# A change to a kernel

A Trainium2 kernel in raw Bass. Each change is traced through the code before it is run; then its result is given, and at the end why.

## The inputs

From the reference program:

~~~python
kernel_name = 'mk_prb_d2_jaxref_r4_6f8ba7'
~~~

The reference program's inputs, by name, type and shape:

~~~text
L0_attn_x: float32 [8, 512, 256]
L0_attn_Wq: float32 [256, 1024]
L0_attn_Wk: float32 [256, 1024]
L0_attn_Wv: float32 [256, 512]
L0_attn_Wa: float32 [256, 8]
L0_attn_Wb: float32 [256, 8]
L0_attn_Wg: float32 [256, 512]
L0_attn_Wo: float32 [512, 256]
L0_attn_A_log: float32 [8]
L0_attn_dt_bias: float32 [8]
L0_attn_conv_q: float32 [1024, 4]
L0_attn_conv_k: float32 [1024, 4]
L0_attn_conv_v: float32 [512, 4]
L0_attn_o_norm_w: float32 [64]
L0_ffn_q_nw: float32 [255, 256]
L0_ffn_q_nb: float32 [255]
L0_ffn_q_w1: float32 [256, 256, 16]
L0_ffn_q_b1: float32 [256, 16]
L0_ffn_q_w2: float32 [256, 16, 256]
L0_ffn_q_b2: float32 [256, 256]
L0_ffn_k_nw: float32 [255, 256]
L0_ffn_k_nb: float32 [255]
L0_ffn_k_w1: float32 [256, 256, 16]
L0_ffn_k_b1: float32 [256, 16]
L0_ffn_k_w2: float32 [256, 16, 256]
L0_ffn_k_b2: float32 [256, 256]
L0_ffn_v_nw: float32 [255, 256]
L0_ffn_v_nb: float32 [255]
L0_ffn_v_w1: float32 [256, 256, 16]
L0_ffn_v_b1: float32 [256, 16]
L0_ffn_v_w2: float32 [256, 16, 256]
L0_ffn_v_b2: float32 [256, 256]
L0_ffn_f_nw: float32 [255, 256]
L0_ffn_f_nb: float32 [255]
L0_ffn_f_w1: float32 [256, 256, 16]
L0_ffn_f_b1: float32 [256, 16]
L0_ffn_f_w2: float32 [256, 16, 256]
L0_ffn_f_b2: float32 [256, 256]
L1_attn_Wq: float32 [256, 256]
L1_attn_Wk: float32 [256, 256]
L1_attn_Wv: float32 [256, 256]
L1_attn_Wo: float32 [256, 256]
L1_ffn_attn_norm_w: float32 [256]
L1_ffn_ffn_norm_w: float32 [256]
L1_ffn_wq: float32 [256, 256]
L1_ffn_wk: float32 [64, 256]
L1_ffn_wv: float32 [64, 256]
L1_ffn_wo: float32 [256, 256]
L1_ffn_gate_w: float32 [8, 256]
L1_ffn_expert_w: float32 [8, 256, 256]
~~~

## The kernel

This version passes the check below. Parts that the changes do not touch are left out, as marked.

~~~python
import numpy as np
import concourse.bass as bass
from concourse import mybir
from concourse.alu_op_type import AluOpType as ALU
from contextlib import ExitStack
F32 = mybir.dt.float32
BF16 = mybir.dt.bfloat16
I32 = mybir.dt.int32
U32 = mybir.dt.uint32
ACT = mybir.ActivationFunctionType
AX = mybir.AxisListType
ds = bass.ds
P = 128
N_BATCH, SEQ, DIM = 8, 512, 256
TOKENS = N_BATCH * SEQ
TILES = TOKENS // P
TPB = SEQ // P
# ... lines 18 to 36 left out
def rows(ap, b):
    return ap[ds(b * SEQ, SEQ), :].rearrange("(t p) d -> p t d", p=P)
def cols(ap, b):
    return ap[:, :, ds(b * SEQ, SEQ)].rearrange("c p n -> p c n")
class Kernel:
    def __init__(self, nc, ctx, dram):
        self.nc, self.ctx, self.dram = nc, ctx, dram
        self.open = None
        self.psum = ctx.enter_context(nc.psum_tensor("banks", [P, 8, 512], F32))
        self.bank = [self.psum[:, b, :] for b in range(8)]
        self.over = self.sem("stage_over")
        self.weights = self.sem("weights_loaded")
# ... lines 49 to 51 left out
        self.on_tensor, self.on_vector, self.on_scalar, self.on_gpsimd = (self.sems("side_" + n) for n in ("tensor", "vector", "scalar", "gpsimd"))
    def sem(self, name):
        return self.ctx.enter_context(self.nc.semaphore(name))
    def sems(self, name, n=2):
        return [self.sem(f"{name}_{k}") for k in range(n)]
    def keep(self, name, shape, dt=F32):
        return self.ctx.enter_context(self.nc.sbuf_tensor("c_" + name, shape, dt))
    def scoped(self):
        if self.open is not None:
            self.open.close()
        self.open = ExitStack()
        return self.beside()
    def beside(self):
        return lambda name, shape, dt=F32: self.open.enter_context(self.nc.sbuf_tensor("s_" + name, shape, dt))
    def stage(self):
        self.stages += 1
        return self.stages - 1
class Constants:
    LOADS = 14
    END = LOADS * 16
    def __init__(self, g):
        self.g, keep = g, g.keep
        self.n = g.stage()
        g.ident, g.upper, g.ones = (keep(n, [P, P]) for n in ("ident", "upper", "ones"))
        g.mask = keep("mask", [P, 7, 2, P], U32)
        g.tok = keep("tok", [P, TILES])
        g.seg = keep("seg", [P, 4, 2, 64], I32)
        g.lvw, g.iota, g.iota128 = keep("lvw", [P, 256]), keep("iota", [P, 64]), keep("iota128", [P, 64])
# ... lines 80 to 86 stand in the diff
    def sync(self, e):
        g, D = self.g, self.g.dram
        for t, n in ((g.ident, "ident"), (g.upper, "upper"), (g.ones, "ones"), (g.mask, "mask"), (g.wab, "wab"), (g.tok, "tok"), (g.negm_f, "negm"), (g.negl, "negl")):
            e.dma_start(t[:], D[n]).then_inc(self.g.weights, 16)
        for t, n in ((g.lvw, "lvw"), (g.iota, "iota"), (g.iota128, "iota128"), (g.dtb, "L0_attn_dt_bias"), (g.alog, "L0_attn_A_log"), (g.onw, "L0_attn_o_norm_w")):
            e.dma_start(t[:], D[n][None, :].broadcast_to((P, D[n].shape[0]))).then_inc(self.g.weights, 16)
        e.wait_ge(self.g.weights, self.END)
        e.sem_inc(g.over, 1)
# ... lines 95 to 106 stand in the diff
    def scalar(self, e):
        e.sem_inc(self.g.over, 1)
    def gpsimd(self, e):
        e.sem_inc(self.g.over, 1)
class Norms:
    V, T, S = 29, 5, 5
    def __init__(self, g):
        self.g = g
        self.n = g.stage()
        own = g.scoped()
        two = lambda name, shape: [own(f"{name}_{k}", shape) for k in range(2)]
        self.x, self.xn, self.xf = (two(n, [P, TPB, DIM]) for n in ("x_in", "xn_rows", "xf_rows"))
        self.xnT, self.xfT = (two(n, [P, KC, SEQ]) for n in ("xn_cols", "xf_cols"))
        self.stat, self.stat2 = (two(n, [P, TPB, 6]) for n in ("stat", "stat2"))
        self.mv, self.mv2 = (two(n, [P, TPB, 2]) for n in ("mv", "mv2"))
        self.rs = two("rs", [P, TPB, 4])
        self.ab = two("ab", [P, TPB, 2 * HEADS])
        self.x_in, self.rows_out, self.cols_out, self.ab_out = g.loaded[0], g.stored[0], g.stored[1], g.stored[2]
        self.on_vector, self.on_tensor, self.on_scalar = g.on_vector, g.on_tensor, g.on_scalar
    def sync_side(self, e, k, i):
        g, D, b = self.g, self.g.dram, 2 * i + k
        v, s = self.V * i, self.S * i
        if i:
            e.wait_ge(self.on_vector[k], v - self.V + 13)
        e.dma_start(self.x[k][:], rows(D["x"], b)).then_inc(self.x_in[k], 16)
        yield
        e.wait_ge(self.on_vector[k], v + 26)
        e.dma_start(rows(D["xf"], b), self.xf[k][:]).then_inc(self.rows_out[k], 16)
# ... lines 135 to 153 left out
        g, bk = self.g, self.g.bank[4 * k:4 * k + 4]
# ... lines 155 to 210 left out
        g, bk, rs = self.g, self.g.bank[4 * k:4 * k + 4], self.rs[k]
# ... lines 212 to 234 left out
    def tensor_side(self, e, k, i):
        g, bk = self.g, self.g.bank[4 * k:4 * k + 4]
        me, v, s = self.on_tensor[k], self.V * i, self.S * i
        e.wait_ge(self.on_vector[k], v + 13)
        for c in range(KC):
            for t in range(TPB):
                ins = e.transpose(bk[c][:, t * P:(t + 1) * P], self.xn[k][:, t, c * P:(c + 1) * P], g.ident[:])
# ... lines 242 to 244 left out
        for c in range(KC):
            for t in range(TPB):
                ins = e.transpose(bk[2 + c][:, t * P:(t + 1) * P], self.xf[k][:, t, c * P:(c + 1) * P], g.ident[:])
# ... lines 248 to 268 left out
class Decays:
    def __init__(self, g):
# ... lines 271 to 277 left out
        self.ab_in, self.kinds_out = g.sem("decays_ab_loaded"), g.sem("decays_kinds_stored")
        self.logits, self.on_scalar, self.sums, self.made = (g.sem("decays_" + n) for n in ("logits", "scalar", "sums", "kinds_made"))
# ... lines 280 to 289 left out
    def vector(self, e):
        g, z, m, az, sp, gg, out, N, bk = self.g, self.z, self.m, self.az, self.sp, self.gg, self.out, self.N, self.g.bank
        a_in = self.ab[:, :, :, 0, :].rearrange("p b t h -> p (b t) h")
        v3 = lambda t: t[:].rearrange("p (n h) -> p n h", h=HEADS)
        bc = lambda t: t[:, None, :].broadcast_to((P, N // HEADS, HEADS))
# ... lines 295 to 342 left out
    def tensor(self, e):
        g, N, bk = self.g, self.N, self.g.bank
        e.wait_ge(g.over, 5 * self.n)
        e.wait_ge(self.logits, 6)
        e.matmul(bk[0][:, 0:N], g.upper[:], self.gg[:], start=True, stop=True)
        e.matmul(bk[1][:, 0:N], g.ones[:], self.gg[:], start=True, stop=True).then_inc(self.sums, 1)
# ... lines 349 to 353 left out
class Delta:
# ... lines 355 to 359 left out
    def __init__(self, g, routes):
# ... lines 361 to 366 left out
        self.xT = sb("d_xT", [P, KC, SEQ])
        two = lambda n, shape: [sb(f"d_{n}{j}", shape) for j in range(2)]
        self.kd, self.kq, self.sgw = two("kinds", [P, KINDS, TPB, H]), two("kq", [P, H, 2, SEQ]), two("gate", [P, TPB, 256])
        self.kdec, self.v = two("kdec", [P, TPB, H, P]), two("v", [P, TPB, H, 64])
        self.vT = sb("d_vT", [P, 2, SEQ])
        self.square, self.sums = sb("d_square", [P, 2, H, P]), sb("d_sums", [P, 2, TPB * H])
        self.norm, self.inv2, self.eq = sb("d_norm", [P, TPB * H]), sb("d_inv2", [P, TPB * H]), two("eq", [P, TPB * H])
        self.E, self.M, self.X, self.W = (two(n, [P, H, P]) for n in ("E", "M", "X", "W"))
        self.Dm = [sb(f"d_DD{j}", [P, H, P]) for j in range(4)]
        self.Pf = [sb(f"d_Pf{j}", [P, H, P]) for j in range(4)]
        self.S, self.R, self.U, self.T1 = (sb(n, [P, H, 64]) for n in ("d_S", "d_R", "d_U", "d_T1"))
        self.o, self.o2 = sb("d_o", [P, TPB, H, 64]), sb("d_o2", [P, TPB, H, 64])
        self.ss = sb("d_ss", [P, TPB * H])
        sem = lambda n: g.sem("delta_" + n)
        self.xT_in, self.og_out = sem("xT_loaded"), sem("og_stored")
        self.kd_in = g.sems("delta_kinds_loaded")
        self.projected, self.gated, self.v_turned, self.k_turned, self.q_turned = (sem(n) for n in ("projected", "gated", "v_turned", "k_turned", "q_turned"))
        self.tap0, self.silu, self.gate_made, self.v_made, self.norm_root = (sem(n) for n in ("tap0", "silu", "gate_made", "v_made", "norm_root"))
        self.tap, self.scaled, self.kdec_made = (sem(n) for n in ("tap", "scaled", "kdec_made"))
        self.k_squared, self.q_squared, self.v_scaled, self.gate_weighted = (sem(n) for n in ("k_squared", "q_squared", "v_scaled", "gate_weighted"))
        self.G, self.E_made, self.KQ, self.M_made, self.D_made, self.ones_set, self.MT = (sem(n) for n in ("G", "E_made", "KQ", "M_made", "D_made", "ones_set", "MT"))
        self.AX, self.W_made, self.XAX, self.X_made, self.WP, self.P_made = (sem(n) for n in ("AX", "W_made", "XAX", "X_made", "WP", "P_made"))
        self.P_begun, self.X_turned, self.P_copied = (sem(n) for n in ("P_begun", "X_turned", "P_copied"))
        self.S_zero, self.QS, self.Uh, self.O1, self.stepped = (sem(n) for n in ("S_zero", "QS", "Uh", "O1", "stepped"))
        self.o_squared, self.o_normed, self.o_root, self.o_gated = (sem(n) for n in ("o_squared", "o_normed", "o_root", "o_gated"))
# ... lines 392 to 408 left out
    def project_tensor(self, e, n):
        g, bk, par = self.g, self.g.bank, n % 2
# ... lines 411 to 434 left out
        for q in range(2):
# ... lines 436 to 439 left out
            for t in (2 * q, 2 * q + 1):
                for h in range(2):
                    ins = e.transpose(bk[7 - q][:, (t % 2) * 256 + h * P:(t % 2) * 256 + (h + 1) * P], vT[:, h, t * P:(t + 1) * P], g.ident[:])
# ... lines 443 to 445 left out
        for t in range(TPB):
# ... lines 447 to 450 left out
            for h in range(H):
                ins = e.transpose(bk[7][:, h * P:(h + 1) * P], kq[:, h, 0, t * P:(t + 1) * P], g.ident[:])
# ... lines 453 to 458 left out
            for h in range(H):
                ins = e.transpose(bk[6][:, h * P:(h + 1) * P], kq[:, h, 1, t * P:(t + 1) * P], g.ident[:])
# ... lines 461 to 465 left out
        g, bk, par, cw = self.g, self.g.bank, n % 2, self.cw
# ... lines 467 to 507 left out
    def project_vector(self, e, n):
        g, bk, par, cw = self.g, self.g.bank, n % 2, self.cw
        yield
        for j, (what, h) in enumerate(self.ITEMS):
            b, k0, d = 6 + j % 2, self.TAP[what] + 4 * h, self.dest(par, what, h)
            for a in (1, 2, 3):
# ... lines 514 to 517 left out
                e.scalar_tensor_tensor(d[:, a:], bk[b][:, 0:SEQ - a], cw[:, par, k0 + 3 - a:k0 + 4 - a], d[:, a:], ALU.mult, ALU.add).then_inc(self.tap, 1)
# ... lines 519 to 522 left out
        for t in range(TPB):
            e.wait_ge(self.k_squared, 4 * n + t + 1)
            e.tensor_tensor(self.kdec[par][:, t], bk[7][:].rearrange("p (h n) -> p h n", h=H), self.kd[par][:, 5, t, :, None].broadcast_to((P, H, P)), ALU.mult).then_inc(self.kdec_made, 1)
# ... lines 526 to 534 left out
        e.tensor_tensor(weights, weights, self.inv2[:, None, :].broadcast_to((P, 2, TPB * H)), ALU.mult).then_inc(me, 1)
        yield
        yield
    def project_gpsimd(self, e, n):
# ... lines 539 to 543 left out
        e.tensor_tensor(gate, gate, g.onw[:, None, :].broadcast_to((P, 16, 64)), ALU.mult).then_inc(self.gate_weighted, 1)
# ... lines 545 to 549 left out
        e.tensor_tensor(v, v, self.norm[:, :, None].broadcast_to((P, TPB * H, 64)), ALU.mult).then_inc(self.v_scaled, 1)
        yield
    def setup_tensor(self, e, n, t):
        g, bk, par, m, p = self.g, self.g.bank, n % 2, 2 * n + t // 2, t % 2
# ... lines 554 to 556 left out
        e.matmul(low[:].rearrange("p (h n) -> p h n", h=H), g.identb[:], g.negm[:, None, :].broadcast_to((P, H, P)), start=True, stop=False, skip_group_check=True)
        e.wait_ge(self.kd_in[par], 16 * (n // 2 + 1))
        for h in range(H):
            ins = e.matmul(low[:, h * P:(h + 1) * P], kd[:, 0, t, h:h + 1].broadcast_to((P, P)), g.upper[:], start=False, stop=True, skip_group_check=True)
# ... lines 561 to 574 left out
        for h in range(H):
            ins = e.transpose(high[:, h * P:(h + 1) * P], self.M[p][:, h, :], g.ident[:])
# ... lines 577 to 579 left out
        bk, par, m, p = self.g.bank, n % 2, 2 * n + t // 2, t % 2
# ... lines 581 to 588 left out
    def setup_vector(self, e, n, t):
        g, bk, par, m, p = self.g, self.g.bank, n % 2, 2 * n + t // 2, t % 2
# ... lines 591 to 610 left out
        e.copy_predicated(self.Pf[t][:], g.mask[:, 0, 0, None, :].broadcast_to((P, H, P)), M[:]).then_inc(self.P_begun, 1)
        yield
        e.wait_ge(self.MT, 2 * m + p + 1)
        e.copy_predicated(self.X[p][:], g.mask[:, 0, 1, None, :].broadcast_to((P, H, P)), bk[2 * p + 1][:].rearrange("p (h n) -> p h n", h=H)).then_inc(self.X_made, 1)
        yield
    def setup_gpsimd(self, e, n, t):
# ... lines 617 to 621 left out
        e.tensor_copy(self.X[p][:], g.ident[:, None, :].broadcast_to((P, H, P))).then_inc(self.ones_set, 1)
        if n:
            e.wait_ge(self.Uh, 4 * (n - 1) + t + 1)
        e.tensor_copy(self.Pf[t][:], g.ident[:, None, :].broadcast_to((P, H, P))).then_inc(self.ones_set, 1)
        yield
        yield
    def invert_tensor(self, e, n, pair):
        g, bk, m = self.g, self.g.bank, 2 * n + pair
# ... lines 630 to 634 left out
        for l in range(1, 7):
            last = l == 6
            nW = 64 if last else P
            for p in range(2):
# ... lines 639 to 643 left out
                if l > 1:
                    for h in range(H):
                        ins = e.transpose(b[:, h * P:(h + 1) * P], self.X[p][:, h, :], g.ident[:])
                    ins.then_inc(self.X_turned, 1)
            yield
            for p in range(2):
                a, b, Pf, W = bk[2 * p], bk[2 * p + 1], self.Pf[2 * pair + p], self.W[p]
# ... lines 651 to 655 left out
                if not last:
                    for h in range(H):
                        ins = e.matmul(a[:, h * P:(h + 1) * P], Pf[:, h, :], W[:, h, :], start=True, stop=True)
                    ins.then_inc(self.XAX, 1)
                else:
                    for h in range(H):
                        ins = e.matmul(b[0:64, h * 64:(h + 1) * 64], W[:, h, 0:64], Pf[:, h, 64:P], start=True, stop=True)
                    ins.then_inc(self.WP, 1)
                yield
    def invert_scalar(self, e, n, pair):
        bk, m = self.g.bank, 2 * n + pair
# ... lines 667 to 671 left out
        for l in range(1, 7):
            nW = 64 if l == 6 else P
            for p in range(2):
# ... lines 675 to 679 left out
                e.activation(self.W[p][:, :, 0:nW], bk[2 * p][:].rearrange("p (h n) -> p h n", h=H)[:, :, 0:nW], ACT.Copy).then_inc(self.W_made, 1)
# ... lines 681 to 686 left out
    def invert_vector(self, e, n, pair):
        g, bk, m = self.g, self.g.bank, 2 * n + pair
# ... lines 689 to 693 left out
        for l in range(1, 7):
            yield
            for p in range(2):
                a, b, Pf = bk[2 * p], bk[2 * p + 1], self.Pf[2 * pair + p]
                if l < 6:
                    e.wait_ge(self.XAX, 10 * m + 2 * (l - 1) + p + 1)
                    e.copy_predicated(self.X[p][:], g.mask[:, l, 1, None, :].broadcast_to((P, H, P)), a[:].rearrange("p (h n) -> p h n", h=H)).then_inc(self.X_made, 1)
# ... lines 701 to 715 left out
    def state_tensor(self, e, n, pair):
        bk, par = self.g.bank, n % 2
        kq, S = self.kq[par], self.S
        for t in (2 * pair, 2 * pair + 1):
# ... lines 720 to 733 left out
            for h in range(H):
                ins = e.matmul(bk[4][:, h * 64:h * 64 + 64], self.Pf[t][:, h, :], self.R[:, h, :], start=True, stop=True)
# ... lines 736 to 748 left out
    def state_vector(self, e, n, pair):
        bk, par = self.g.bank, n % 2
        kd, S, R, U, T1, o, o2, ss = self.kd[par], self.S, self.R, self.U, self.T1, self.o, self.o2, self.ss
# ... lines 752 to 754 left out
        for t in (2 * pair, 2 * pair + 1):
            s = 4 * n + t
            hb = lambda k: kd[:, k, t, :, None].broadcast_to((P, H, 64))
            e.wait_ge(self.QS, s + 1)
            e.tensor_tensor(R[:], ps(4, 0), hb(4), ALU.mult).then_inc(me, 1)
            e.wait_ge(self.v_scaled, n + 1)
            e.wait_ge(me, 7 * s + 1)
            e.tensor_tensor(R[:], self.v[par][:, t], R[:], ALU.subtract).then_inc(me, 1)
# ... lines 763 to 775 left out
        if pair:
# ... lines 777 to 784 left out
            e.tensor_tensor(flat(o2), flat(o), ss[:, :, None].broadcast_to((P, 16, 64)), ALU.mult).then_inc(self.o_normed, 1)
# ... lines 786 to 876 left out
class Routes:
    RT, V, SORT, PLACED = 8, 29, 44, 32
    ROUNDS = TILES // RT
    LEAD, RANKING, SEATING = 8, 28, N_BATCH + 1
    def __init__(self, g, trees, rows_in, cols_in, banks, before=None):
# ... lines 882 to 893 left out
        if before is None:
            sem, sems = (lambda n: g.sem("routes_" + n)), (lambda n: g.sems("routes_" + n))
            self.tree_in, self.xT_in, self.logits, self.routed, self.counts, self.sorting, self.marked = (sem(n) for n in ("tree_loaded", "xT_loaded", "logits", "routed", "counts", "sorting", "marked"))
# ... lines 897 to 903 left out
    def steps_sync(self, e):
        D = self.g.dram
        for F in self.trees:
# ... lines 907 to 910 left out
            e.dma_start(self.nb[:], D["nb"][F][None, :].broadcast_to((P, LEAVES))).then_inc(self.tree_in, 16)
# ... lines 912 to 925 left out
    def steps_tensor(self, e):
        g, NB = self.g, len(self.banks)
        for F in self.trees:
# ... lines 929 to 949 left out
            for step in range(self.RANKING):
                if step in (0, 1, 2, 16):
                    matrix, q = ((g.onesb, 0), (g.onesb, 1), (g.upperb, 0), (g.upperb, 1))[min(step, 3)]
# ... lines 953 to 960 left out
    def leaves_vector(self, e, F, i):
# ... lines 962 to 966 left out
        for q in range(4):
            e.wait_ge(self.logits, 4 * r + q + 1)
            e.scalar_tensor_tensor(bit[:, 2 * q:2 * q + 2, :], self.banks[(4 * i + q) % len(self.banks)][:].rearrange("p (t n) -> p t n", t=2), -1.0, self.nb[:, None, :].broadcast_to((P, 2, LEAVES)), ALU.mult, ALU.is_lt).then_inc(me, 1)
# ... lines 970 to 984 left out
        e.tensor_tensor(bit[:, :, 0:NODES], pr[:, :, 0:NODES], g.lvw[:, None, 0:NODES].broadcast_to((P, self.RT, NODES)), ALU.mult).then_inc(me, 1)
# ... lines 986 to 989 left out
    def sort_vector(self, e, F):
# ... lines 991 to 1027 left out
        e.tensor_tensor(tg(c2), tg(c2), st[:, None, :].broadcast_to((P, TILES, GROUPS)), ALU.add).then_inc(me, 1)
# ... lines 1029 to 1045 left out
        e.tensor_tensor(c3(32, 32), st[:, None, :].broadcast_to((P, 32, 32)), g.iota128[:, 0:32, None].broadcast_to((P, 32, 32)), ALU.is_lt).then_inc(me, 1)
# ... lines 1047 to 1051 left out
        e.tensor_tensor(c3(32, 32), g.iota128[:, None, 0:32].broadcast_to((P, 32, 32)), st[:, :, None].broadcast_to((P, 32, 32)), ALU.is_le).then_inc(me, 1)
# ... lines 1053 to 1058 left out
        for n, r in enumerate((ra, rg)):
            e.wait_ge(me, s0 + 38 + 2 * n)
            e.tensor_tensor(c3(63, 32), r[:, None, :].broadcast_to((P, 63, 32)), ir[:, 1:64, None].broadcast_to((P, 63, 32)), ALU.is_le).then_inc(me, 1)
# ... lines 1062 to 1149 left out
class Segments:
    U, LAG = 9, 2
    COLUMNS_FROM = 6
    def __init__(self, g, trees, act, before=None):
# ... lines 1154 to 1163 left out
        if before is None:
            sem, sems = (lambda n: g.sem("segments_" + n)), (lambda n, k=2: g.sems("segments_" + n, k))
            self.xs_in, self.acc_in, self.w_in, self.unsorted = sems("xs_loaded"), sems("biases_loaded"), sems("weights_loaded", U), sems("unsorted", 4)
            self.turned, self.column0, self.column1, self.numbered = (sem(n) for n in ("turned", "columns_by_scalar", "columns_by_vector", "numbered"))
            self.hidden, self.activated, self.masked, self.output, self.added = (sem(n) for n in ("hidden", "activated", "masked", "output", "added"))
        else:
            self.xs_in, self.acc_in, self.w_in, self.unsorted = before.xs_in, before.acc_in, before.w_in, before.unsorted
            self.turned, self.column0, self.column1, self.numbered = before.turned, before.column0, before.column1, before.numbered
            self.hidden, self.activated, self.masked, self.output, self.added = before.hidden, before.activated, before.masked, before.output, before.added
# ... lines 1173 to 1185 left out
    def columns_tensor(self, e, F, b, step):
# ... lines 1187 to 1191 left out
        for t in range(TPB):
            if step < 2:
                ins = e.transpose(bank[:, t * P:(t + 1) * P], xs[:, t, step * P:(step + 1) * P], self.g.ident[:])
            else:
                ins = e.matmul(bank[:, t * P:(t + 1) * P], xs[:, t, LEAF:LEAF + 1].broadcast_to((P, P)), self.g.ident[:], start=True, stop=True)
        ins.then_inc(self.turned, 1)
    def columns_scalar(self, e, F, b, step):
        u, dst = 8 * F + b, (self.xsT[F % 2][:, 0, :], None, self.lrow[F % 2])[step]
        if b == 0 and step == 0 and F >= self.trees[0] + 2:
            e.wait_ge(self.masked, SEGS * (F - 1))
        e.wait_ge(self.turned, 3 * u + step + 1)
        e.activation(dst[:, b * SEQ:(b + 1) * SEQ], self.g.bank[6][:], ACT.Copy).then_inc(self.column0, 1)
    def columns_vector(self, e, F, b):
# ... lines 1205 to 1212 left out
        e.tensor_copy(self.xsT[F % 2][:, 1, b * SEQ:(b + 1) * SEQ], self.g.bank[7][:]).then_inc(self.column1, 1)
# ... lines 1214 to 1231 left out
    def sync(self, e):
        first, last = self.trees[0], self.trees[-1]
# ... lines 1234 to 1241 left out
        for Q in self.span():
# ... lines 1243 to 1245 left out
            if F < last and self.ahead(n, 0) is not None:
                self.load_rows(e, F + 1, self.ahead(n, 0))
            for b in range(N_BATCH):
                at = SEGS * F + 4 * b + 41
                if F < last and b < 6 and Q == at:
# ... lines 1251 to 1253 left out
        for j in range(4):
            e.wait_ge(self.unsorted[j], 128 * (last + 1))
        e.sem_inc(self.g.over, 1)
    def tensor(self, e):
        g, bk, at = self.g, self.g.bank, {}
        first, last = self.trees[0], self.trees[-1]
# ... lines 1260 to 1263 left out
        for Q in range(SEGS * first, SEGS * (last + 1) + self.LAG):
            F, n, j = Q // SEGS, Q % SEGS, Q % self.U
            if F <= last:
# ... lines 1267 to 1277 left out
            if F < last:
# ... lines 1279 to 1282 left out
            if q >= SEGS * first:
                e.wait_ge(self.masked, q + 1)
# ... lines 1285 to 1287 left out
        e.wait_ge(self.output, SEGS * (last + 1))
        e.sem_inc(g.over, 1)
    def scalar(self, e):
        bk, first, last = self.g.bank, self.trees[0], self.trees[-1]
# ... lines 1292 to 1295 left out
        for Q in self.span():
            F, n = Q // SEGS, Q % SEGS
            if Q >= 4:
                e.wait_ge(self.masked, Q - 3)
            e.wait_ge(self.hidden, Q + 1)
            e.activation(self.hT[Q % 4][:], bk[Q % 3][:, 0:P], self.act, bias=self.w12[Q % self.U][:, 256:257]).then_inc(self.activated, 1)
            if F < last:
# ... lines 1303 to 1305 left out
        e.wait_ge(self.activated, SEGS * (last + 1))
        e.sem_inc(self.g.over, 1)
    def vector(self, e):
        g, bk, at = self.g, self.g.bank, {}
        first, last = self.trees[0], self.trees[-1]
# ... lines 1311 to 1313 left out
        for Q in range(SEGS * first, SEGS * (last + 1) + self.LAG):
            F, n = Q // SEGS, Q % SEGS
            if F <= last:
# ... lines 1317 to 1323 left out
                e.scalar_tensor_tensor(self.hm[Q % 4][:], self.lrow[F % 2][:, ds(at[Q], P)], self.w12[Q % self.U][:, 257:258], self.hT[Q % 4][:], ALU.is_equal, ALU.mult).then_inc(self.masked, 1)
# ... lines 1325 to 1334 left out
            if F < last and self.ahead(n - 2, 1) is not None:
                self.columns_vector(e, F + 1, self.ahead(n - 2, 1))
        e.wait_ge(self.added, SEGS * (last + 1))
# ... lines 1338 to 1353 left out
class Attention:
    T0, V0, S0 = Norms.T * 4, Norms.V * 4, Norms.S * 4
    L0, R0, C0 = (4 * 16, 0, 0, 0), 4 * 16, 4 * 32
    T, V, S = 18, 23, 7
    def __init__(self, g):
# ... lines 1359 to 1363 left out
        self.qT, self.kT, self.yT = (two(n, [P, KC, SEQ]) for n in ("qT", "kT", "yT"))
        self.pr = [two(f"pr{j}", [P, SEQ]) for j in range(TPB)]
# ... lines 1366 to 1390 left out
    def tensor_side(self, e, s, i):
        g, bk = self.g, self.g.bank[4 * s:4 * s + 4]
        me, v0, s0 = g.on_tensor[s], self.V0 + self.V * i, self.S0 + self.S * i
        yield
        for src, n, first in ((self.q, 0, 0), (self.k, 1, 2)):
# ... lines 1396 to 1399 left out
            for c in range(KC):
                for t in range(TPB):
                    ins = e.transpose(bk[first + c][:, t * P:(t + 1) * P], src[s][:, t, c * P:(c + 1) * P], g.ident[:])
# ... lines 1403 to 1412 left out
        for t in range(TPB):
            yield
            e.wait_ge(g.on_scalar[s], s0 + 3 + t)
            for k in range(TPB):
                ins = e.transpose(bk[t][:, k * P:(k + 1) * P], self.pr[t][s][:, k * P:(k + 1) * P], g.ident[:])
# ... lines 1418 to 1427 left out
        for c in range(KC):
            for t in range(TPB):
                ins = e.transpose(bk[c][:, t * P:(t + 1) * P], self.y[s][:, t, c * P:(c + 1) * P], g.ident[:])
# ... lines 1431 to 1441 left out
        g, bk, st = self.g, self.g.bank[4 * s:4 * s + 4], self.st[s]
# ... lines 1443 to 1484 left out
        g, D, bk, st, b = self.g, self.g.dram, self.g.bank[4 * s:4 * s + 4], self.st[s], 2 * i + s
# ... lines 1486 to 1520 left out
class Combine:
# ... lines 1522 to 1524 left out
    T, V, S, G = 9, 23, 8, 3
    END = Delta.END + 32
    def __init__(self, g):
# ... lines 1528 to 1532 left out
        self.og, self.ogT = two("og", [P, TPB, 512]), two("ogT", [P, 4, SEQ])
        self.x, self.y, self.ff, self.xn, self.a, self.a2 = (two(n, [P, TPB, DIM]) for n in ("x", "y", "ff", "xn", "a", "a2"))
        self.xnT, self.aT = (two(n, [P, KC, SEQ]) for n in ("xnT", "aT"))
# ... lines 1536 to 1551 left out
    def sync(self, e):
# ... lines 1553 to 1555 left out
        e.dma_start(self.w[:], D["L1_ffn_attn_norm_w"][None, :].broadcast_to((P, DIM))).then_inc(g.weights, 16)
# ... lines 1557 to 1562 left out
    def tensor_side(self, e, s, i):
        g, bk = self.g, self.g.bank[4 * s:4 * s + 4]
# ... lines 1565 to 1570 left out
        for c in range(4):
            for t in range(TPB):
                ins = e.transpose(bk[c][:, t * P:(t + 1) * P], self.og[s][:, t, c * P:(c + 1) * P], g.ident[:])
# ... lines 1574 to 1584 left out
        for c in range(KC):
            for t in range(TPB):
                ins = e.transpose(bk[2 + c][:, t * P:(t + 1) * P], self.xn[s][:, t, c * P:(c + 1) * P], g.ident[:])
# ... lines 1588 to 1590 left out
        for c in range(KC):
            for t in range(TPB):
                ins = e.transpose(bk[c][:, t * P:(t + 1) * P], self.a[s][:, t, c * P:(c + 1) * P], g.ident[:])
# ... lines 1594 to 1605 left out
        g, bk = self.g, self.g.bank[4 * s:4 * s + 4]
# ... lines 1607 to 1662 left out
        g, D, bk, rs, b = self.g, self.g.dram, self.g.bank[4 * s:4 * s + 4], self.rs[s], 2 * i + s
# ... lines 1664 to 1706 left out
        for s in range(2):
            e.wait_ge(g.on_scalar[s], self.S0 + 4 * self.S)
        e.sem_inc(g.over, 1)
    def gpsimd_side(self, e, s, i):
        g, x, y, ff = self.g, self.x[s], self.y[s], self.ff[s]
        me, v0, g0 = g.on_gpsimd[s], self.V0 + self.V * i, self.G0 + self.G * i
        yield
        e.wait_ge(g.loaded[1][s], self.L0[1] + 16 * (i + 1))
        e.wait_ge(g.loaded[3][s], self.L0[3] + 16 * (i + 1))
        e.tensor_tensor(y[:], x[:], y[:], ALU.add).then_inc(me, 1)
        e.wait_ge(g.loaded[2][s], self.L0[2] + 16 * (i + 1))
        e.wait_ge(me, g0 + 1)
        e.tensor_tensor(x[:], y[:], ff[:], ALU.add).then_inc(me, 1)
        for _ in range(17):
            yield
        e.wait_ge(g.on_vector[s], v0 + 15)
        e.tensor_tensor(self.a2[s][:], self.xn[s][:], self.xn[s][:], ALU.mult).then_inc(me, 1)
        yield
    def gpsimd(self, e):
        g = self.g
        e.wait_ge(g.over, 5 * self.n)
        for i in range(N_BATCH // 2):
            finish(self.gpsimd_side(e, 0, i), self.gpsimd_side(e, 1, i))
        for s in range(2):
            e.wait_ge(g.on_gpsimd[s], self.G0 + 4 * self.G)
        e.sem_inc(g.over, 1)
class SecondLayer:
# ... lines 1734 to 1740 stand in the diff
    LT, LV, LS, LG = 28, 33, 28, 12
    FROM = (0, 512, 896, 1152)
    ET, EV, ES, EG = 19, 58, 3, 3
    def __init__(self, g):
        self.g = g
        self.n = g.stage()
        sb, NH, HD, NE = g.scoped(), self.NH, self.HD, self.NE
        self.w, self.wv, self.wo = sb("g_w", [P, KC, 5 * P]), sb("g_wv", [P, KC, P]), sb("g_wo", [P, KC, DIM])
        self.w_l, self.wo_l = sb("l_w", [P, KC, 768]), sb("l_wo", [P, KC, DIM])
        self.we, self.wg, self.w_e = sb("m_we", [P, KC, NE * DIM]), sb("m_wg", [P, KC, NE]), sb("m_w", [P, DIM])
        self.va = sb("l_va", [P, TPB, NH, HD + 1])
        self.aT, self.qkT = sb("g_aT", [P, KC, SEQ]), [sb(f"g_qkT{k}", [P, 5, SEQ]) for k in range(2)]
        self.v, self.ones_row = [sb(f"g_v{k}", [P, TPB, P]) for k in range(2)], sb("g_ones_row", [P, 1])
        self.nmax, self.pT = sb("g_nmax", [P, TPB, P]), [sb(f"g_pT{k}", [P, 4, n]) for k, n in enumerate(self.COLUMNS)]
        self.oT, self.rden = sb("g_oT", [P, SEQ]), sb("g_rden", [P, TPB, 4])
        self.at, self.aoT = [sb(f"g_at{k}", [P, TPB, DIM]) for k in range(2)], sb("g_aoT", [P, KC, 256])
        self.xn = sb("g_xn", [P, TPB, DIM])
        self.xT = sb("l_xT", [P, KC, SEQ])
        self.qk, self.ex = (sb("l_" + n, [P, TPB, 512]) for n in ("qk", "ex"))
        self.ss, self.fT, self.sT = sb("l_ss", [P, 3, TPB * 8]), sb("l_qkT", [P, 4, SEQ]), sb("l_sT", [P, NH, 1280])
        self.den = sb("l_den", [P, TPB, 4])
        self.y_l, self.yT, self.lo = sb("l_y", [P, TPB, DIM]), sb("l_yT", [P, KC, SEQ]), sb("l_lo", [P, TPB, DIM])
        self.h, self.x1, self.lin, self.tt, self.t2 = (sb("m_" + n, [P, TPB, DIM]) for n in ("h", "x1", "lin", "t", "t2"))
        self.tT = sb("m_tT", [P, KC, SEQ])
        self.rs_e, self.lg = sb("m_rs", [P, TPB, 4]), sb("m_lg", [P, TPB, NE])
        self.m8, self.ix, self.ixf = sb("m_m8", [P, TPB, 8]), sb("m_ix", [P, TPB, 8], U32), sb("m_ixf", [P, TPB, 8])
        self.cw, self.c1, self.comb = sb("m_cw", [P, TPB, 4]), sb("m_c1", [P, TPB, NE]), sb("m_comb", [P, TPB, NE])
        sem = lambda n: g.sem("second_" + n)
        self.ones_made = sem("ones_made")
# ... lines 1770 to 1776 stand in the diff
        self.xT_in, self.lo_out = sem("linear_xT_loaded"), sem("linear_stored")
        self.exp_t, self.exp_v, self.exp_s, self.exp_g = (sem("experts_" + n) for n in ("tensor", "vector", "scalar", "gpsimd"))
        self.h_in, self.x1_in, self.lin_in, self.out_stored = (sem("experts_" + n) for n in ("h_loaded", "x1_loaded", "linear_loaded", "out_stored"))
    def grouped_sync(self, e):
        D = self.g.dram
        e.dma_start(self.aT[:], cols(D["aT"], 0)).then_inc(self.aT_in, 16)
        for m in range(-1, self.ROUNDS + 2):
            b, j = m // 4, m % 4
            yield
            if j == 0 and m >= 0 and b + 1 < N_BATCH:
                e.wait_ge(self.projected, 2 * (b + 1))
                e.dma_start(self.aT[:], cols(D["aT"], b + 1)).then_inc(self.aT_in, 16)
            if j == 3 and 0 <= b < N_BATCH:
                if b:
                    e.wait_ge(self.h_out, 16 * b)
                e.dma_start(self.xn[:], rows(D["xn2"], b)).then_inc(self.xn_in, 16)
            for _ in range(7):
                yield
            if j == 1 and m > 4:
                e.wait_ge(self.h_made, 2 * b)
                e.dma_start(rows(D["h"], b - 1), self.xn[:]).then_inc(self.h_out, 16)
    def project_tensor(self, e, b):
        bk, aT = self.g.bank, self.aT
        e.wait_ge(self.aT_in, 16 * (b + 1))
        if b:
            e.wait_ge(self.exped, 3 * (4 * b - 2))
        for j in range(4):
            for c in range(KC):
                ins = e.matmul(bk[j][:], self.w[:, c, j * P:(j + 1) * P], aT[:, c, :], start=(c == 0), stop=(c == 1))
        ins.then_inc(self.projected, 1)
        e.wait_ge(self.qk_made, 3 * b + 1)
        for c in range(KC):
            e.matmul(bk[0][:], self.w[:, c, 4 * P:5 * P], aT[:, c, :], start=(c == 0), stop=(c == 1))
        for t in range(TPB):
            for c in range(KC):
                ins = e.matmul(bk[1][:, t * P:(t + 1) * P], aT[:, c, t * P:(t + 1) * P], self.wv[:, c, :], start=(c == 0), stop=(c == 1))
        ins.then_inc(self.projected, 1)
    def scores_tensor(self, e, m, u):
        bk, qkT, j = self.g.bank, self.qkT[m // 4 % 2], m % 4
        if u == 0 and (m == 0 or j == 3 and m < self.ROUNDS - 4):
            e.wait_ge(self.qk_made, 3 * ((m + 1) // 4 + 1))
        elif m and 3 * (m - 1) + u:
            e.wait_ge(self.exped, 3 * (m - 1) + u)
        elif u:
            e.wait_ge(self.maxed, self.MAXED[u - 1])
# ... lines 1822 to 1840 stand in the diff
        if u == 0 and m:
            e.wait_ge(self.o_out, m)
        e.wait_ge(self.exped, 3 * m + u + 1)
        for c, a in self.EXPONENTIALS[u]:
            for k in range(4):
                ins = e.matmul(self.g.bank[5][32 * k:32 * k + 32, c * P:SEQ], v[:, c, 32 * k:32 * k + 32], self.pT[u][:, k, a:a + SEQ - c * P], start=(c == 0), stop=(c == 3), skip_group_check=True)
        ins.then_inc(self.valued, 1)
    def half_of(self, m):
        return (m // 4 - 1, m % 4) if m >= 4 and m % 4 < 2 else None
    def grouped_tensor(self, e):
        g, turns, R = self.g, self.g.bank[4], self.ROUNDS
        for m in range(-1, R + 2):
            half = self.half_of(m)
            yield
            if m == -1:
                self.project_tensor(e, 0)
            if m % 4 == 2 and 0 <= m < R - 4:
                self.project_tensor(e, m // 4 + 1)
            for c in range(3):
                yield
                if m + 1 < R:
                    self.scores_tensor(e, m + 1, c)
                if c == 1 and 1 <= m <= R:
                    e.wait_ge(self.o_out, m)
                    e.wait_ge(self.q_made, min(m + 1, R))
                    for t in range(TPB):
                        ins = e.transpose(turns[:, t * P:(t + 1) * P], self.oT[:, t * P:(t + 1) * P], g.ident[:])
                    ins.then_inc(self.turned, 1)
                yield
                if 0 <= m < R:
                    self.scores_T_tensor(e, m, c)
                if c == 0 and 1 <= m <= R:
                    self.values_tensor(e, m - 1, 2)
                elif c and 0 <= m < R:
                    self.values_tensor(e, m, c - 1)
                if c == 1 and half:
                    b, q = half
                    e.wait_ge(self.normed, 2 * min(m, R))
                    if m > R:
                        e.wait_ge(self.h_made, 2 * b + q)
                    for k in range(KC):
                        for t in range(2):
                            ins = e.transpose(turns[:, k * 256 + t * P:k * 256 + (t + 1) * P], self.at[b % 2][:, 2 * q + t, k * P:(k + 1) * P], g.ident[:])
                    ins.then_inc(self.e_turned, 1)
                if c == 2 and half:
                    b, q = half
                    e.wait_ge(self.e_copied, 2 * b + q + 1)
                    for t in range(2):
                        for k in range(KC):
                            ins = e.matmul(turns[:, t * 256:(t + 1) * 256], self.aoT[:, k, t * P:(t + 1) * P], self.wo[:, k, :], start=(k == 0), stop=(k == 1))
# ... lines 1891 to 1897 stand in the diff
                    e.wait_ge(self.normed, 2 * m)
                for t in range(TPB):
                    ins = e.transpose(turns[:, t * P:(t + 1) * P], self.nmax[:, t, :], g.ident[:])
                ins.then_inc(self.max_turned, 1)
    def grouped_vector(self, e):
        g, psum, turns, R = self.g, self.g.psum, self.g.bank[4], self.ROUNDS
        for m in range(-1, R + 2):
            half = self.half_of(m)
            yield
# ... lines 1907 to 1920 stand in the diff
                    b, j = (m - 1) // 4, (m - 1) % 4
                    o = turns[:].rearrange("p (t k d) -> p t k d", t=TPB, k=4)
                    e.wait_ge(self.turned, m)
                    if m > 1:
                        e.wait_ge(self.normed, 2 * m - 2)
                    e.reciprocal(self.rden[:], o[:, :, :, 16]).then_inc(self.normed, 1)
                    if j == 0 and b >= 2:
                        e.wait_ge(self.e_turned, 2 * (b - 1))
# ... lines 1929 to 1939 stand in the diff
                e.wait_ge(self.e_out, 2 * b + q + 1)
                e.tensor_tensor(self.xn[:, 2 * q:2 * q + 2, :], turns[:].rearrange("p (t n) -> p t n", t=2), self.xn[:, 2 * q:2 * q + 2, :], ALU.add).then_inc(self.h_made, 1)
            yield
            if m + 1 < R:
                q = self.qkT[(m + 1) // 4 % 2][:, (m + 1) % 4, :]
                e.wait_ge(self.max_turned, m + 2)
                e.tensor_tensor(q, turns[:], q, ALU.add).then_inc(self.q_made, 1)
    def project_scalar(self, e, b):
        psum, qkT, v = self.g.psum, self.qkT[b % 2], self.v[b % 2]
        heads = lambda a: a.rearrange("p t (k d) -> p t k d", k=4)[:, :, :, 0:16]
        if b >= 2:
            e.wait_ge(self.scored_T, 12 * (b - 1))
            e.wait_ge(self.valued, 12 * (b - 1))
        e.wait_ge(self.projected, 2 * b + 1)
        e.activation(qkT[:, 0:4, :], psum[:, 0:4, :], ACT.Copy, scale=0.25).then_inc(self.qk_made, 1)
        e.wait_ge(self.projected, 2 * b + 2)
        e.activation(qkT[:, 4, :], psum[:, 0, :], ACT.Identity, bias=self.ones_row[:, 0:1]).then_inc(self.qk_made, 1)
        e.activation(heads(v[:]), heads(psum[:, 1, :].rearrange("p (t n) -> p t n", t=TPB)), ACT.Copy).then_inc(self.qk_made, 1)
    def grouped_scalar(self, e):
        g, psum, R = self.g, self.g.psum, self.ROUNDS
        e.wait_ge(self.g.weights, self.END)
        e.wait_ge(self.ones_made, 6)
        for m in range(-1, R + 2):
            half = self.half_of(m)
            yield
            if m == -1:
                self.project_scalar(e, 0)
            if m % 4 == 2 and 0 <= m < R - 4:
                self.project_scalar(e, m // 4 + 1)
            for c in range(3):
                yield
                if c == 2 and half:
                    b, q = half
                    e.wait_ge(self.e_turned, 2 * b + q + 1)
                    if 2 * b + q:
                        e.wait_ge(self.e_out, 2 * b + q)
                    e.activation(self.aoT[:], g.bank[4][:].rearrange("p (k n) -> p k n", k=KC), ACT.Copy).then_inc(self.e_copied, 1)
                yield
# ... lines 1978 to 1984 stand in the diff
                        e.wait_ge(self.turned, m - 1)
                    e.wait_ge(self.valued, 3 * m)
                    e.activation(self.oT[:], g.bank[5][:], ACT.Copy).then_inc(self.o_out, 1)
            yield
    def grouped_gpsimd(self, e):
        for _ in range(8 * (self.ROUNDS + 3)):
            yield
    def linear_sync(self, e, b):
        if b:
            e.wait_ge(self.lin_t, self.LT * (b - 1) + 8)
        e.dma_start(self.xT[:], cols(self.g.dram["xn2T"], b)).then_inc(self.xT_in, 16)
        for _ in range(22):
            yield
    def linear_tensor(self, e, b):
        g, bk, fT = self.g, self.g.bank[6:8], self.fT
        me, pt, pv, ps = self.lin_t, self.LT * b, self.LV * b, self.LS * b
        for t in range(TPB):
            yield
            if t == 0:
                e.wait_ge(self.xT_in, 16 * (b + 1))
                if b == 1:
                    e.wait_ge(self.lin_s, ps)
                elif b:
                    e.wait_ge(self.exp_v, self.EV * (b - 1))
            else:
                e.wait_ge(self.lin_s, ps + 3 * t - 1)
            for c in range(KC):
                ins = e.matmul(bk[0][:], self.xT[:, c, t * P:(t + 1) * P], self.w_l[:, c, 0:512], start=(c == 0), stop=(c == 1))
# ... lines 2013 to 2018 left out
        for t in range(TPB):
# ... lines 2020 to 2027 left out
            for j in range(4):
                ins = e.transpose(bk[t % 2][:, j * P:(j + 1) * P], self.qk[:, t, j * P:(j + 1) * P], g.ident[:])
            ins.then_inc(me, 1)
        for n in range(8):
# ... lines 2032 to 2038 left out
            for q in range(2):
                a = 64 * q
                ins = e.matmul(bk[q][:, 0:SEQ - c * P], fT[a:a + 64, 2 + j, c * P:(c + 1) * P], fT[a:a + 64, j, c * P:SEQ], start=True, stop=True)
# ... lines 2042 to 2057 left out
        for c in range(KC):
            for t in range(TPB):
                ins = e.transpose(bk[c][:, t * P:(t + 1) * P], self.y_l[:, t, c * P:(c + 1) * P], g.ident[:])
# ... lines 2061 to 2069 left out
    def linear_vector(self, e, b):
        bk, ss, den = self.g.bank[6:8], self.ss, self.den
# ... lines 2072 to 2090 left out
        for n in range(8):
# ... lines 2092 to 2098 left out
            e.tensor_scalar(self.sT[:, 2 * j + 1, self.FROM[c]:self.FROM[c] + SEQ - c * P], bk[1][:, 0:SEQ - c * P], ss[:, 2, 8 * c + 5 + 2 * j:8 * c + 6 + 2 * j], None, ALU.mult).then_inc(me, 1)
        if b:
            e.wait_ge(self.lin_t, pt - self.LT + 26)
        for t in range(TPB):
# ... lines 2103 to 2109 left out
            e.tensor_tensor(self.y_l[:, t, :].rearrange("p (h d) -> p h d", h=self.NH), o[:, :, 0:64], den[:, t, :, None].broadcast_to((P, self.NH, 64)), ALU.mult).then_inc(me, 1)
# ... lines 2111 to 2116 left out
    def linear_scalar(self, e, b):
        bk, ss, lo = self.g.bank[6:8], self.ss, self.lo
# ... lines 2119 to 2136 left out
        for n in range(8):
# ... lines 2138 to 2142 left out
            e.activation(self.sT[:, 2 * j, self.FROM[c]:self.FROM[c] + SEQ - c * P], bk[0][:, 0:SEQ - c * P], ACT.Copy, scale=ss[:, 2, 8 * c + 4 + 2 * j:8 * c + 5 + 2 * j]).then_inc(me, 1)
# ... lines 2144 to 2156 left out
    def linear_gpsimd(self, e, b):
# ... lines 2158 to 2164 left out
        for n in range(8):
            yield
            c, j = n // 2, n % 2
            diagonal = self.sT[:, 2 * j:2 * j + 2, self.FROM[c]:self.FROM[c] + P]
            e.wait_ge(self.lin_s, ps + 18 + n)
            e.wait_ge(self.lin_v, pv + 13 + n)
            e.affine_select(diagonal, diagonal, [[0, 2], [1, P]], ALU.is_ge, 0.0, base=0, channel_multiplier=-1).then_inc(me, 1)
# ... lines 2172 to 2187 left out
    def experts_tensor(self, e, b):
        g, bk, NE, tT = self.g, self.g.bank[6:8], self.NE, self.tT
# ... lines 2190 to 2197 left out
        for c in range(KC):
            for t in range(TPB):
                ins = e.transpose(bk[c][:, t * P:(t + 1) * P], self.tt[:, t, c * P:(c + 1) * P], g.ident[:])
# ... lines 2201 to 2223 left out
    def experts_vector(self, e, b):
        g, bk, NE, h, x1, rs, lg = self.g, self.g.bank[6:8], self.NE, self.h, self.x1, self.rs_e, self.lg
        m8, ix, ixf, cw, c1, comb = self.m8, self.ix, self.ixf, self.cw, self.c1, self.comb
        me, pt, pv, ps = self.exp_v, self.ET * b, self.EV * b, self.ES * b
        io = g.iota[:, None, 0:NE].broadcast_to((P, TPB, NE))
# ... lines 2229 to 2265 left out
        for k, dst in enumerate((c1, comb)):
            e.tensor_tensor(dst[:], ixf[:, :, k:k + 1].broadcast_to((P, TPB, NE)), io, ALU.is_equal).then_inc(me, 1)
            e.wait_ge(me, pv + 22 + 2 * k)
            e.tensor_tensor(dst[:], dst[:], cw[:, :, 2 + k:3 + k].broadcast_to((P, TPB, NE)), ALU.mult).then_inc(me, 1)
# ... lines 2270 to 2330 left out
    def sync(self, e):
# ... lines 2332 to 2335 left out
        e.dma_start(self.w_e[:], D["L1_ffn_ffn_norm_w"][None, :].broadcast_to((P, DIM))).then_inc(self.g.weights, 16)
# ... lines 2337 to 2398 left out
def constants():
    r = np.arange(P)
    c = {"ident": np.eye(P, dtype=np.float32), "ones": np.ones((P, P), np.float32)}
    c["upper"] = (r[:, None] <= r[None, :]).astype(np.float32)
    c["negm"] = np.where(r[:, None] <= r[None, :], 0.0, -1e30).astype(np.float32)
    c["negl"] = np.ascontiguousarray(c["negm"].T)
# ... lines 2405 to 2453 left out
def kernel(**inputs):
# ... lines 2455 to 2460 left out
    return r.results[0]["out"].reshape(N_BATCH, SEQ, DIM)
~~~

## The check

Each version is built for the chip and then run in the instruction-level simulator with its race detector on. The run must end, and the outputs must be finite and agree with the reference within bounds. A version can fail by a data race, a semaphore race, a deadlock, NaN or inf, wrong values, a read of memory that it has not written, or a refusal by the build. The simulator fills memory that was never written with NaN and refuses most reads of bytes that still belong to an earlier tile.

## Change 1, to the kernel above

~~~diff
--- before.py
+++ after.py
@@ -80,7 +80,7 @@
         g.wab = keep("wab", [P, KC, 16])
         g.dtb, g.alog, g.onw = keep("L0_attn_dt_bias", [P, 8]), keep("L0_attn_A_log", [P, 8]), keep("L0_attn_o_norm_w", [P, 64])
         g.negm_f, g.negl = keep("negm", [P, P]), keep("negl", [P, P])
-        g.identb, g.onesb, g.upperb, g.negm = (keep(n, [P, P], BF16) for n in ("identb", "onesb", "upperb", "negmb"))
+        g.identb, g.onesb, g.upperb, g.negm, g.neglb = (keep(n, [P, P], BF16) for n in ("identb", "onesb", "upperb", "negmb", "neglb"))
         g.ea = keep("ea", [P, 8])
         g.eps5, g.eps6, g.one = keep("eps5", [P, 1]), keep("eps6", [P, 1]), keep("one", [P, 1])
         self.rounded = g.sem("constants_rounded")
@@ -95,12 +95,12 @@
     def vector(self, e):
         g = self.g
         e.wait_ge(self.g.weights, self.END)
-        for t, source in ((g.identb, g.ident), (g.onesb, g.ones), (g.upperb, g.upper), (g.negm, g.negm_f)):
+        for t, source in ((g.identb, g.ident), (g.onesb, g.ones), (g.upperb, g.upper), (g.negm, g.negm_f), (g.neglb, g.negl)):
             e.tensor_copy(t[:], source[:]).then_inc(self.rounded, 1)
         e.memset(g.eps5[:], 1e-5).then_inc(self.rounded, 1)
         e.memset(g.eps6[:], 1e-6).then_inc(self.rounded, 1)
         e.memset(g.one[:], 1.0).then_inc(self.rounded, 1)
-        e.wait_ge(self.rounded, 7)
+        e.wait_ge(self.rounded, 8)
         e.sem_inc(g.over, 1)
     def tensor(self, e):
         e.sem_inc(self.g.over, 1)
@@ -1734,7 +1734,7 @@
     NH, HD, NE = 4, 64, 8
     ROUNDS = 4 * N_BATCH
     MAXIMA = (((0, 0), (1, P)), ((2, 0),), ((3, 0),))
-    MAXED = (3, 5, 7)
+    MAXED = (2, 3, 4)
     EXPONENTIALS = (((0, 0),), ((1, 0),), ((2, 0), (3, 256)))
     COLUMNS = (512, 384, 384)
     END = Combine.END + 9 * 16
@@ -1770,7 +1770,7 @@
         self.aT_in, self.xn_in, self.h_out = sem("aT_loaded"), sem("xn_loaded"), sem("h_stored")
         self.projected, self.qk_made = sem("projected"), sem("qk_made")
         self.scored, self.maxed, self.max_turned, self.q_made = (sem(n) for n in ("scored", "maxed", "max_turned", "q_made"))
-        self.scored_T, self.exped, self.masked, self.valued = (sem(n) for n in ("scored_T", "exped", "masked", "valued"))
+        self.scored_T, self.exped, self.valued = (sem(n) for n in ("scored_T", "exped", "valued"))
         self.o_out, self.turned, self.normed = (sem(n) for n in ("o_out", "turned", "normed"))
         self.e_turned, self.e_copied, self.e_out, self.h_made = (sem(n) for n in ("e_turned", "e_copied", "e_out", "h_made"))
         self.lin_t, self.lin_v, self.lin_s, self.lin_g = (sem("linear_" + n) for n in ("tensor", "vector", "scalar", "gpsimd"))
@@ -1822,19 +1822,25 @@
         for t, a in self.MAXIMA[u]:
             W = (t + 1) * P
             for k in range(4):
-                ins = e.matmul(bk[k][:, a:a + W], qkT[32 * k:32 * k + 16, j, t * P:(t + 1) * P], qkT[32 * k:32 * k + 16, 4, 0:W], start=True, stop=True)
+                ins = e.matmul(bk[k][:, a:a + W], qkT[32 * k:32 * k + 16, j, t * P:(t + 1) * P], qkT[32 * k:32 * k + 16, 4, 0:W], start=True, stop=False, skip_group_check=True)
+        for t, a in self.MAXIMA[u]:
+            for k in range(4):
+                ins = e.matmul(bk[k][:, a + t * P:a + (t + 1) * P], self.g.identb[:], self.g.neglb[:], start=False, stop=True, skip_group_check=True)
         ins.then_inc(self.scored, 1)
     def scores_T_tensor(self, e, m, u):
         bk, qkT, j = self.g.bank, self.qkT[m // 4 % 2], m % 4
         if u == 0:
             e.wait_ge(self.q_made, m + 1)
         if m + 1 < self.ROUNDS:
-            e.wait_ge(self.maxed, 7 * (m + 1) + self.MAXED[u])
+            e.wait_ge(self.maxed, 4 * (m + 1) + self.MAXED[u])
         else:
             e.wait_ge(self.exped, 3 * m + u)
         for c, a in self.EXPONENTIALS[u]:
             for k in range(4):
-                ins = e.matmul(bk[k][:, a:a + SEQ - c * P], qkT[32 * k:32 * k + 17, 4, c * P:(c + 1) * P], qkT[32 * k:32 * k + 17, j, c * P:SEQ], start=True, stop=True)
+                ins = e.matmul(bk[k][:, a:a + SEQ - c * P], qkT[32 * k:32 * k + 17, 4, c * P:(c + 1) * P], qkT[32 * k:32 * k + 17, j, c * P:SEQ], start=True, stop=False, skip_group_check=True)
+        for c, a in self.EXPONENTIALS[u]:
+            for k in range(4):
+                ins = e.matmul(bk[k][:, a:a + P], self.g.identb[:], self.g.negm[:], start=False, stop=True, skip_group_check=True)
         ins.then_inc(self.scored_T, 1)
     def values_tensor(self, e, m, u):
         v = self.v[m // 4 % 2]
@@ -1891,7 +1897,7 @@
                     ins.then_inc(self.e_out, 1)
             yield
             if m + 1 < R:
-                e.wait_ge(self.maxed, 7 * (m + 2))
+                e.wait_ge(self.maxed, 4 * (m + 2))
                 if half:
                     e.wait_ge(self.h_made, 2 * half[0] + half[1] + 1)
                 elif m >= 1:
@@ -1907,14 +1913,10 @@
             for c in range(3):
                 yield
                 if m + 1 < R:
-                    units, done = self.MAXIMA[c], 7 * (m + 1) + (0, 3, 5)[c]
-                    last = units[-1][1] + units[-1][0] * P
-                    diagonal = psum[:, 0:4, last % 256:last + P].rearrange("p k (n w) -> p k n w", w=P)[:, :, ::2] if len(units) > 1 else psum[:, 0:4, last:last + P].rearrange("p k (n w) -> p k n w", w=P)
+                    units = self.MAXIMA[c]
                     e.wait_ge(self.scored, 3 * (m + 1) + c + 1)
-                    e.tensor_tensor(diagonal, diagonal, g.negl[:, None, None, :].broadcast_to((P, 4, len(units), P)), ALU.add).then_inc(self.maxed, 1)
                     if c == 0 and m >= 0:
                         e.wait_ge(self.max_turned, m + 1)
-                    e.wait_ge(self.maxed, done + 1)
                     for t, a in units:
                         e.tensor_reduce(self.nmax[:, t, :].rearrange("p (k d) -> p k d", k=4)[:, :, 16], psum[:, 0:4, a:a + (t + 1) * P], AX.X, ALU.max, negate=True).then_inc(self.maxed, 1)
                 if c == 1 and 1 <= m <= R:
@@ -1929,11 +1931,6 @@
                     e.wait_ge(self.normed, 2 * m - 1)
                     e.tensor_tensor(self.at[b % 2][:, :, j * 64:(j + 1) * 64].rearrange("p t (k d) -> p t k d", k=4), o[:, :, :, 0:16], self.rden[:, :, :, None].broadcast_to((P, TPB, 4, 16)), ALU.mult).then_inc(self.normed, 1)
                 yield
-                if 0 <= m < R:
-                    n = len(self.EXPONENTIALS[c])
-                    diagonal = psum[:, 0:4, 0:256 * n - P].rearrange("p k (n w) -> p k n w", w=P)[:, :, ::2]
-                    e.wait_ge(self.scored_T, 3 * m + c + 1)
-                    e.tensor_tensor(diagonal, diagonal, g.negm_f[:, None, None, :].broadcast_to((P, 4, n, P)), ALU.add).then_inc(self.masked, 1)
             if half:
                 b, q = half
                 e.wait_ge(self.xn_in, 16 * (b + 1))
@@ -1978,7 +1975,7 @@
                 if 0 <= m < R:
                     if m:
                         e.wait_ge(self.valued, 3 * (m - 1) + c + 1)
-                    e.wait_ge(self.masked, 3 * m + c + 1)
+                    e.wait_ge(self.scored_T, 3 * m + c + 1)
                     e.activation(self.pT[c][:], psum[:, 0:4, 0:self.COLUMNS[c]], ACT.Exp).then_inc(self.exped, 1)
                 if c == 0 and 1 <= m <= R:
                     if m > 1:
~~~

### Trace

1. The hunks, in order.
- Constants init: adds `g.neglb`, [128,128] bf16, 256 B per partition.
- Constants vector: a fifth `tensor_copy`, `g.negl` to `g.neglb`; the wait on `rounded` goes from 7 to 8.
- `MAXED` goes from (3,5,7) to (2,3,4).
- The semaphore `masked` is dropped.
- `scores_tensor` and `scores_T_tensor`: fp32 score matmuls get `stop=False, skip_group_check=True`; then a bf16 identity matmul with `start=False` adds the mask on the diagonal block in banks 0-3. The `maxed` factor goes from 7 to 4.
- `grouped_tensor`: `maxed` wait is 4*(m+2).
- `grouped_vector`: both in-place mask adds and their waits go.
- `grouped_scalar`: Exp waits `scored_T` in place of `masked`.

2. Constants. The loop gives 5 increments and the memsets 3, so 8 meets `e.wait_ge(self.rounded, 8)`. `g.negl` is loaded under `weights`, waited at END. `g.over` then orders the copies before later stages that wait on it. -1e30 is finite in bf16. The printed SecondLayer tiles sum to about 193,000 B and the printed constants to about 15,000 B with `neglb` included. That is near 208,240 B against about 212,800 B, so about 4,600 B remain in that stage. Other stages' tiles are partly left out; 256 B is small.

3. Counts on `maxed`. Per round the vector engine issues one reduce per unit: 2, 1, 1, thus 4, with cumulative values 2, 3, 4. Round 0 (m=-1): the tensor engine at u=1 waits `MAXED[0]`=2 and at u=2 waits 3. `nmax` transposes wait 4*(m+2)=4. For m=0, `scores_T_tensor(0, c)` waits 4+2, 4+3, 4+4, which are round 1's reduces. For m=31, `m + 1 < self.ROUNDS` is false and `exped` 93+u is used. No count is off.

4. Order around the removed vector work. Was an ordering lost with `masked`? Scores of unit c in round m+1 are written after `exped` 3m+c. The reduce waits `scored` 3(m+1)+c+1. The transposed scores then wait for that reduce through `maxed`. Exp waits `scored_T` 3m+c+1, and the next scores wait for Exp through `exped`. At u=0, where `qk_made` replaces that wait, Exp precedes the projection copy in scalar program order, and `project_tensor` itself waits on `exped`. The removed `wait_ge(self.maxed, done + 1)` ordered only the mask add before the reduce, and the add is gone. The `max_turned` wait still guards `nmax`. No cycle appears either: in a trip with c, tensor scores, vector reduce, tensor transposed scores and Exp follow each other.

5. Operands. `out = lhsT.T @ rhs` with the identity gives the mask itself: `neglb` has 0 where column <= row, right for queries on partitions; `negm` has 0 where row <= column, right for keys on partitions. Both operands are bf16 in SBUF, and the output is 128 fp32 columns within one bank. Column placement: t=0 at 0:128, t=1 at 128+128=256:384, t=2 at 256:384, t=3 at 384:512; each is the diagonal tile of its unit. In the transposed pass it is a:a+128, also correct. Each score matmul to bank k uses row group k, and the mask matmul uses all 128 rows, so it shares array rows with each of them; MATMULs complete in program order by the Trainium skill's TensorE page.

6. Accumulation bits. The Trainium skill's PSUM page states that a matmul flagged as first clears the written bits over the whole 2 KiB bank on the quadrants it writes, and that a matmul without the flag overwrites where a bit is clear. Is any bit cleared between a score and its mask? All score matmuls of a unit run first, each with `start=True`, then all masks.
- `MAXIMA[1]` and `MAXIMA[2]` have one entry, so one start per bank: bits of 0:384 or 0:512 stay set and the mask adds. Correct.
- `EXPONENTIALS[0]` and `[1]` have one entry each: cols 0:512 and 0:384, mask at 0:128 adds. Correct.
- `MAXIMA[0]` = ((0,0),(1,128)): bank k gets 0:128 with start, then 128:384 with start. The second clears the bits of 0:128. The mask for t=0 then overwrites 0:128 with 0 or -1e30; the mask for t=1 at 256:384 adds.
- `EXPONENTIALS[2]` = ((2,0),(3,256)): bank k gets 0:256, then 256:384 with start, which clears 0:256. The mask for c=2 at 0:128 overwrites the scores; the mask for c=3 at 256:384 adds.
All four banks and all 128 partitions are covered, since both writes span 128 output partitions.

7. Effect of the first case. The row maximum for query tile 0 is the maximum of the mask, 0. `nmax` is only the shift carried in the seventeenth row. Softmax does not change under a shift: numerator and the denominator read at `o[:, :, :, 16]` scale together. With moderate scores exp stays finite, so this case alone may be harmless.

8. Effect of the second case. For key tile 2 and query tile 2 (tokens 256 to 383), the block that Exp reads holds 0 at allowed pairs and -1e30 elsewhere. `pT[2]` becomes exactly 1 or 0 there, instead of exp(s - max). The other blocks of the same query rows, from key tiles 0 and 1, still carry exp(s - max). The weights no longer share one shift, so `valued` adds unscored weights of 1 to correct ones, and the normalised output for those 128 tokens of every batch and head is biased toward the newest 1 to 128 keys. `skip_group_check` only silences the group check; it does not restore bits. The size depends on the spread of scores, whose weights are not printed; with scores of order one the weights are several times too large.

9. Does another outcome come earlier? The values stay finite: exp gives 0 or 1 in the damaged block, and denominators are at least 1 there. Every read column was written by a matmul in that unit: Exp reads 0:384 in unit 2, all written. No unordered access was found.

10. Forecast. The certain fault is the overwrite in `EXPONENTIALS[2]`: the second `start=True` in the bank clears the first entry's bits before its mask arrives. It occurs on every schedule and damages the attention output silently, a finite error in the comparison. The overwrite in `MAXIMA[0]` ranks below it, since the shift cancels. Only a very narrow score spread would hide the error.

Verdict before the run: it gives wrong values (chance of passing: 8 in 100).

### Result

The version produced NaN or inf.

~~~text
NonfiniteError: dt.float32@banks_set:[[4096, 128], [1, 2048]]_acted has 9 nonfinite elements, 0.0034332275390625%
~~~

## Trying a fix

Step 6 found the bits cleared in `MAXIMA[0]`; step 7 wrongly thought it perhaps harmless. `[1, 2048]` is four banks of 512, likely `Exp` of unit 0: tile 0's shift is 0, so 9 large scores overflow. Each entry's mask must precede the next start, in `EXPONENTIALS[2]` too.

~~~diff
--- before.py
+++ after.py
@@ -1824,5 +1824,4 @@
             for k in range(4):
                 ins = e.matmul(bk[k][:, a:a + W], qkT[32 * k:32 * k + 16, j, t * P:(t + 1) * P], qkT[32 * k:32 * k + 16, 4, 0:W], start=True, stop=False, skip_group_check=True)
-        for t, a in self.MAXIMA[u]:
             for k in range(4):
                 ins = e.matmul(bk[k][:, a + t * P:a + (t + 1) * P], self.g.identb[:], self.g.neglb[:], start=False, stop=True, skip_group_check=True)
@@ -1839,5 +1838,4 @@
             for k in range(4):
                 ins = e.matmul(bk[k][:, a:a + SEQ - c * P], qkT[32 * k:32 * k + 17, 4, c * P:(c + 1) * P], qkT[32 * k:32 * k + 17, j, c * P:SEQ], start=True, stop=False, skip_group_check=True)
-        for c, a in self.EXPONENTIALS[u]:
             for k in range(4):
                 ins = e.matmul(bk[k][:, a:a + P], self.g.identb[:], self.g.negm[:], start=False, stop=True, skip_group_check=True)
~~~

Each mask now follows the scores of its own entry while their bits are set, so it adds. The next entry's start clears only bits, and the finished columns keep their data. Every unit still ends in one increment on its last mask, so no count or space total moves. What remains is a second fault hidden by the early stop, such as an ordering that the removed vector work supplied; step 4 found none. Chance of passing: 88 in 100.

The patched version passed the check.

The pass bears out the cause: with each mask issued before the next start in its bank, no nonfinite value remains and the outputs agree. It cures the fault and keeps the masks on TensorE, with no wait added and nothing of the change given up. Of the printed activations of this stage, only the Exp of unit 0 and the projection's Copy read all 2048 columns of banks 0 to 3, and the Copy reads projections that the change does not touch, so the message points to that Exp. The hunk for `EXPONENTIALS[2]` was not run alone, so its own effect is not proven. The patched version was not run on a chip. No other printed place needs the same repair.

## Why change 1 failed

The rule that decides the case is the one step 6 takes from the Trainium skill's PSUM page, measured on trn2: a start clears the written bits of the whole bank on the quadrants it writes, not the data, and raises no error. A chip would be harmed. Before the change one matmul wrote each block and VectorE added the mask, so no accumulation depended on the bits.

The trace in hindsight. Step 6 found the right overwrite, `MAXIMA[0]` included. Step 7 then released it: "With moderate scores exp stays finite, so this case alone may be harmless." The score size was assumed. The printed path through `negate=True` into `nmax`, and `e.tensor_tensor(q, turns[:], q, ALU.add)`, exists to keep Exp's argument at or below zero for allowed pairs. With the maximum replaced by 0 that bound is gone for query tile 0, and nothing printed bounds the scores.

Step 9's "The values stay finite" is false. Its reason, "exp gives 0 or 1 in the damaged block", holds for unit 2 but leaves out the unshifted block in unit 0, whose Exp comes earlier in each round. Step 10 ranked the two in the wrong order and forecast "a finite error in the comparison", which the run did not reach. The weights are not printed, so the code alone could not prove the overflow, but it was the earlier possible failure.

Step 8's second overwrite is real by the same rule. Its wrong values were not run separately, and the patched version does not have it.

To carry over. When a mask moves into a PSUM accumulation, check that no other `start=True` enters the same bank and quadrants between a group's first matmul and its last. If the damaged result is a softmax maximum, follow it to the Exp, since a lost shift can overflow before wrong values are compared.
